# A change to a kernel

A Trainium2 kernel in raw Bass. Each change is traced through the code before it is run; then its result is given, and at the end why.

## The inputs

From the reference program:

~~~python
kernel_name = 'mk_xattn_ffn_d1_seqx_r4_c2f571'
~~~

The reference program's inputs, by name, type and shape:

~~~text
x: float32 [8, 512, 512]
ctx_2048: float32 [8, 64, 512]
itok_Sx4_0_63: int32 [512, 4]
L0_xattn_desc_router: float32 [64, 512]
L0_xattn_W_q: float32 [512, 512]
L0_xattn_b_q: float32 [512]
L0_ffn_Wg: float32 [8, 512]
L0_ffn_W1: float32 [1792, 512]
L0_ffn_W2: float32 [512, 1792]
L0_ffn_W3: float32 [1792, 512]
L0_ffn_A1: float32 [8, 32, 512]
L0_ffn_B1: float32 [8, 1792, 32]
L0_ffn_A2: float32 [8, 32, 1792]
L0_ffn_B2: float32 [8, 512, 32]
L0_ffn_A3: float32 [8, 32, 512]
L0_ffn_B3: float32 [8, 1792, 32]
~~~

## The kernel

This version passes the check below. Parts that the changes do not touch are left out, as marked.

~~~python
import concourse.bass as bass
from concourse import mybir
from contextlib import ExitStack
P = 128
B, S, H, F = 8, 512, 512, 1792
N, TOK = 64, 4
E, R = 8, 32
ER = E * R
KC = H // P
TT = S // P
FC = F // P
PAIRS = FC // 2
# ... lines 13 to 21 left out
NCLASS = 6
WIDE = 3
AREA = B * S
C_HOT, C_FOLD, C_PAIR = 0, 2 * E, 3 * E
C_RW, C_RS, C_NB, C_ID = 3 * E + 2, 3 * E + 4, 3 * E + 5, 3 * E + 6
TABLE = 32
UPB, DNB, LORA = 2 * KC * P, H, 2 * 2 * P
RING = 5
# ... lines 30 to 68 left out
def dp_a(b, t):
    return t if b == 0 else dp_pair(b - 1, PAIRS - 1) - a_tiles(b) + t
def dp_a_last(b):
    return dp_a(b, a_tiles(b) - 1)
DP_LATE = dp_a(1, 0)
def dp_bank(k):
    if 4 <= k < DP_LATE:
        return k % 2
    return k % 3 if k < 4 else (k - DP_LATE) % 3
DP_FREE_AT = [max([q + 1 for q in range(k) if dp_bank(q) == dp_bank(k)], default=0) for k in range(DP_AT[-1])]
# ... lines 79 to 112 left out
EX = E + 1
# ... lines 114 to 133 left out
def stack(m):
    return [slice(x * P // 2, (x + 1) * P // 2) for x in (m, 1 - m)]
# ... lines 136 to 143 left out
def build(nc, io, out):
# ... lines 145 to 150 left out
    hot_scr, rw_scr = dram("hot_scr", (B, C_RW, S), bf16), dram("rw_scr", (B, 2, S))
    with ExitStack() as ctx:
# ... lines 153 to 161 left out
        A_sel = sb("A_sel", [P, 2, 2, KC, 2, P], f32r)
# ... lines 163 to 165 left out
        xn, xs = pair("xn", [P, H]), sb("xs", [P, KC, S])
        sel_t, hot_t = sb("sel_t", [TABLE, S]), sb("hot_t", [TABLE, S], bf16)
# ... lines 168 to 175 left out
        with ExitStack() as early:
# ... lines 177 to 191 left out
            xs_f, sc_t = fr("xs_f", [P, KC, S]), fr("sc_t", [P, S])
            sc, oh = fr("sc", [P, TT, N]), fr("oh", [P, 2, TT, N])
            wd, wd_t = fr("wd", [P, TT, N]), fr("wd_t", [N, S])
            ssq_a, ssq_b = fr("ssq_a", [P, B, TT]), fr("ssq_b", [P, B, TT])
            v_a, ln_a, nt_a = fr("v_a", [P, B, TT]), fr("ln_a", [P, B, TT]), fr("nt_a", [P, B, TT])
            v_b, ln_b, nt_b = fr("v_b", [P, B, TT]), fr("ln_b", [P, B, TT]), fr("nt_b", [P, B, TT])
            rs_a = fr("rs_a", [P, B, TT])
            top_a, ix_a, ixf_a = fr("top_a", [P, TT, 8]), fr("ix_a", [P, TT, 8], u32), fr("ixf_a", [P, TT, 2])
            top_b, ix_b, eix = fr("top_b", [P, TT, 8]), fr("ix_b", [P, TT, 8], u32), fr("eix", [P, B * TT, 2])
            gp_a, eg_a = fr("gp_a", [P, B, TT]), fr("eg_a", [P, B, TT])
            gp_b, eg_b = fr("gp_b", [P, B, TT]), fr("eg_b", [P, B, TT])
            den, w_two = fr("den", [P, TT, 1]), fr("w_two", [P, TT, 2])
            xg, lg = fr("xg", [P, B, TT, EX]), fr("lg", [P, TT, EX])
            MOST = 4 * TT
            ee, hh, cls = fr("ee", [P, TT, 2]), fr("hh", [P, TT, 5]), fr("cls", [P, TT, 1])
            ee_p, hh_p, cls_p = fr("ee_p", [P, MOST, 2]), fr("hh_p", [P, MOST, 5]), fr("cls_p", [P, MOST, 1])
            pf_p = [fr(f"pf_p{x}", [P, PAD + MOST, NCLASS]) for x in range(2)]
            sw, gden, gw = fr("sw", [P, B * TT, 1]), fr("gden", [P, MOST, 1]), fr("gw", [P, MOST, 2])
            dw = fr("dw", [P, MOST, 1])
            c3 = [fr(f"c3_{g}", [P, PAD + group_of(g)[1], NCLASS]) for g in range(len(GROUPS))]
            pf = [fr(f"pf{x}", [P, PAD + TT, NCLASS]) for x in range(2)]
            m2 = fr("m2", [P, B * TT + 1, NCLASS])
            rank, pos = fr("rank", [P, MOST, NCLASS]), fr("pos", [P, MOST])
            pos_u = fr("pos_u", [P, B * TT], u32)
            cnt, over6, over3 = fr("cnt", [P, NCLASS]), fr("over6", [P, NCLASS, 3]), fr("over3", [P, WIDE, 5])
            part6, part3 = fr("part6", [P, NCLASS, NCLASS, 3]), fr("part3", [P, WIDE, WIDE, 5])
            sum6, sum3 = fr("sum6", [P, NCLASS + 1]), fr("sum3", [P, WIDE + 1])
            took6, took3 = fr("took6", [P, NCLASS]), fr("took3", [P, WIDE, 1])
            left6, left3 = fr("left6", [P, WIDE, 2]), fr("left3", [P, WIDE, 1])
            base6, rest3, short3 = fr("base6", [P, WIDE, 2]), fr("rest3", [P, WIDE, 1]), fr("short3", [P, WIDE, 1])
            swap, at_left = fr("swap", [P, 1]), fr("at_left", [P, MIXED * TT])
            lens, rows6, step = fr("lens", [P, WIDE, 2]), fr("rows6", [P, WIDE, 2]), fr("step", [P, NCLASS, NCLASS])
            ends, jump, jumps = fr("ends", [P, NCLASS + 1]), fr("jump", [P, NCLASS + 1]), fr("jumps", [P, NCLASS])
            past, moved = fr("past", [P, PURE * TT, NCLASS]), fr("moved", [P, PURE * TT])
            odd = fr("odd", [P, FINE, 5])
            iota_set, iota_exp, iota_cls = fr("iota_set", [P, N]), fr("iota_exp", [P, E]), fr("iota_cls", [P, NCLASS])
            area_at = fr("area_at", [P, NCLASS])
            tri, ones = fr("tri", [P, P]), fr("ones", [P, P])
            at_mixed = fr("at_mixed", [P, MIXED * TT])
            at_pure, pure_no = fr("at_pure", [P, PURE * TT]), fr("pure_no", [P, PURE])
            lim, lim_e = fr("lim", [P, 5]), fr("lim_e", [P, 5])
            upto, alt = fr("upto", [P, NCLASS, NCLASS, 5]), fr("alt", [P, NCLASS])
        natural.close()
        upl_semi, dnl_semi = pair("upl_semi", [P, 2, 2, P], f32r), pair("dnl_semi", [P, 2, P], f32r)
        def up_tile(j, t):
            return upl_semi[j][:, :, :, :] if t == 2 else upl[j][:, t, :, :, :]
        def dn_base(b, g, j):
            if ending(b, g):
                return A_sel[:, 0, j, :, :, :].rearrange("p k s c -> p (k s c)").rearrange("p (s c) -> p s c", s=2)
            return dnb[j][:, :, :]
        def s_words(b, c):
            j = c % 2
            if ending(b, c // 2):
                return am_hi[:, 0, j, 1, :], am_lo[:, 0, j, 1, :]
            return s_hi[j][:, :], s_lo[j][:, :]
        def dn_tile(j, t):
            return dnl_semi[j][:, :, :] if t == 2 else dnl[j][:, t, :, :]
        upb.append(sb("upb1", [P, 2, 2, H], f32r))
        upl.append(sb("upl1", [P, 2, 2, 2, P], f32r))
        dnb, dnl = pair("dnb", [P, 2, DNB], f32r), pair("dnl", [P, 2, 2, P], f32r)
        xt_hi, xt_lo = sb("xt_hi", [P, KC, S], f32r), sb("xt_lo", [P, KC, S], f32r)
        am_hi, am_lo = sb("am_hi", [P, 2, 2, 2, S], f32r), sb("am_lo", [P, 2, 2, 2, S], f32r)
        mask = pair("mask", [P, 2, 2, S], bf16)
        rw = sb("rw", [P, 2, S])
        gate0, gate1 = pair("gate0_", [P, S]), pair("gate1_", [P, S])
        p_hi, p_lo = pair("p_hi", [P, S], f32r), pair("p_lo", [P, S], f32r)
        q_hi, q_lo = pair("q_hi", [P, S], f32r), pair("q_lo", [P, S], f32r)
        s_hi, s_lo = pair("s_hi", [P, S], f32r), pair("s_lo", [P, S], f32r)
        s_raw = sb("s_raw", [P, S])
        acc.append(sb("acc1", [P, TT, H]))
        g_acc = sb("g_acc", [P, 2, 2, S])
        def a_nat(m, a):
            return row[3][:, m * 2 + a, :]
        def up_from(c):
            return row[0][:, :, :].rearrange("p i c -> p (i c)")[:, 0:UPB + LORA] if c == 1 else up_nat
        def dn_from(c):
            return row[1][:, :, :].rearrange("p i c -> p (i c)")[:, 0:DNB + ER] if c == 1 else dn_nat
        def b2_nat(k):
            return row[4][:, :, :].rearrange("p i c -> p (i c)")[:, k * ER:(k + 1) * ER]
        xA, xA2, xB, xB2 = bank("xA"), bank("xA2"), bank("xB"), bank("xB2")
        dp = [bank(f"dp{i}") for i in range(3)]
        fb = bank("fb")
        pt, p_sc, p_tok, p_wd, p_misc = (xA, xA2, xB, xB2), dp[0], dp[1], dp[2], fb
        small_bank = (xA, xA2, xB, xB2)
        rank_bank = (p_misc, p_misc, p_sc, p_tok)
        def w_bank(u):
            return fb if u == 4 else dp[2]
        turn_bank = (dp[0], dp[1], dp[2], dp[0])
        consts, desc_in, wq_in, tok_in = sem("consts"), sem("desc_in"), sem("wq_in"), sem("tok_in")
        a_in, b2_in, wg_in, ctx_in_s = sem("a_in"), sem("b2_in"), sem("wg_in"), sem("ctx_loaded")
        x_in = [sem(f"x_in{r}") for r in range(RING)]
        desc_ready, desc_done = sem("desc_ready"), sem("desc_done")
        sw_ready, sw_done, sum_ready, sum_done = sem("sw_ready"), sem("sw_done"), sem("sum_ready"), sem("sum_done")
        ctx_ready, ctx_done, cw_ready, cw_done = sem("ctx_ready"), sem("ctx_done"), sem("cw_ready"), sem("cw_done")
        order, order_z = sem("order"), sem("order_z")
        sq, ln_done = sem("sq"), sem("ln_done")
        ve_a, ve_b, rs_a_s, rs_b_s = sem("ve_a"), sem("ve_b"), sem("rs_a_done"), sem("rs_b_done")
        bias_used, rank_read = sem("bias_used"), sem("rank_read")
        rows_ready, rows_done = sem("rows_ready"), sem("rows_done")
        sct_ready, sct_done, tok_ready, tok_done = sem("sct_ready"), sem("sct_done"), sem("tok_ready"), sem("tok_done")
        gap_a, gap_b, eg_a_s, eg_b_s = sem("gap_a"), sem("gap_b"), sem("eg_a_done"), sem("eg_b_done")
        wd_done, wdt_ready, wdt_done = sem("wd_done"), sem("wdt_ready"), sem("wdt_done")
        mix_ready, x1_done, cwg_ready, cwg_done = sem("mix_ready"), sem("x1_done"), sem("cwg_ready"), sem("cwg_done")
        m2_done, rank_ready, pos_done, scat = sem("m2_done"), sem("rank_ready"), sem("pos_done"), sem("scat")
        cnt_ready, idx_done = sem("cnt_ready"), sem("idx_done")
        small_t, small_hi, small_lo = sem("small_t"), sem("small_hi"), sem("small_lo")
        up_nat_in, dn_nat_in, up_one_in, dn_one_in = sem("up_nat_in"), sem("dn_nat_in"), sem("up_one_in"), sem("dn_one_in")
        wt_ready, whi, wlo = sem("wt_ready"), sem("whi"), sem("wlo")
        ab_out = sem("ab_out")
        up_out = [sem(f"up_out{j}") for j in range(2)]
        dn_out = [sem(f"dn_out{j}") for j in range(2)]
        w1_in, w3_in = [sem(f"w1_in{j}") for j in range(2)], [sem(f"w3_in{j}") for j in range(2)]
        upl_in = [sem(f"upl_in{j}") for j in range(2)]
        dn_in = [sem(f"dn_in{j}") for j in range(2)]
        as_in, bs_in = sem("as_in"), sem("bs_in")
        tab_first, got_first = [sem(f"tab_first{i}") for i in range(TT)], [sem(f"got_first{i}") for i in range(TT)]
        ids_first = sem("ids_first")
        got, tab_in, ids_done, xr_done = sem("got"), sem("tab_in"), sem("ids_done"), sem("xr_done")
        xst_ready, xst_done = sem("xst_ready"), sem("xst_done")
        selt_ready, selt_done = sem("selt_ready"), sem("selt_done")
        x1_out, cls_zero = sem("x1_out"), sem("cls_zero")
        spread_made, mask_made, mask_taken = sem("spread_made"), sem("mask_made"), sem("mask_taken")
        plan_consts, eix_done, class_step = sem("plan_consts"), sem("eix_done"), sem("class_step")
        hot_out, rw_out, mask_in, rw_in = sem("hot_out"), sem("rw_out"), sem("mask_in"), sem("rw_in")
        xt_hi_done, xt_ready = sem("xt_hi_done"), sem("xt_ready")
        dp_ready, dp_free = sem("dp_ready"), sem("dp_free")
        am_raw, amh, am_low = sem("am_raw"), sem("amh"), sem("am_low")
        x1base, x3base, seed1, seed3 = sem("x1base"), sem("x3base"), sem("seed1"), sem("seed3")
        x1a, x1b, x3a, x3b = sem("x1a"), sem("x1b"), sem("x3a"), sem("x3b")
        silu0, silu1 = sem("silu0"), sem("silu1")
        gate, p_done, q_done, s_done = sem("gate"), sem("p_done"), sem("q_done"), sem("s_done")
        ph, qh, sh, sl = sem("ph"), sem("qh"), sem("sh"), sem("sl")
        g_prod, g_done, gh, gl = sem("g_prod"), sem("g_done"), sem("gh"), sem("gl")
        y_out = sem("y_out")
        block = ctx.enter_context(nc.Block())
        xr = io["x"].rearrange("b (i p) h -> b p i h", p=P)
        out_rows = out.rearrange("b s h -> (b s) h")
        @block.sync
        def _(sp):
            def load_x(b):
                r = b % RING
                if b >= RING:
                    sp.wait_ge(x1_out, 16 * (b - RING + 1))
                    sp.wait_ge(sq, squares_b_at(b - RING))
                for i in range(TT):
                    sp.dma_start(row[r][:, i, :], xr[b, :, i, :]).then_inc(x_in[r], 16)
            def load_up_nat(c):
                rows, up_nat = slice(c * P, (c + 1) * P), up_from(c)
                for name, col in (("W1", 0), ("W3", H)):
                    sp.dma_start(up_nat[:, col:col + H], io[name][rows, :]).then_inc(up_one_in if c == 1 else up_nat_in, 16)
                for name, col in (("B1", 2 * H), ("B3", 2 * H + ER)):
                    sp.dma_start(up_nat[:, col:col + ER].rearrange("p (e r) -> p e r", e=E),
                                 io[name][:, rows, :].rearrange("e f r -> f e r")).then_inc(up_one_in if c == 1 else up_nat_in, 16)
            def load_dn_nat(c):
                rows, dn_nat = slice(c * P, (c + 1) * P), dn_from(c)
                sp.dma_start(dn_nat[:, 0:H].rearrange("p (k f) -> p k f", k=KC),
                             io["W2"][:, rows].rearrange("(k p) f -> p k f", p=P)).then_inc(dn_one_in if c == 1 else dn_nat_in, 16)
                sp.dma_start(dn_nat[:, H:H + ER].rearrange("p (a f) -> p a f", a=2),
                             io["A2"].rearrange("e r f -> (e r) f")[:, rows].rearrange("(a p) f -> p a f", p=P))\
                  .then_inc(dn_one_in if c == 1 else dn_nat_in, 16)
            def flat(t):
                return t.bitcast(f32)
            def store_up(c):
                j = c % 2
                sp.wait_ge(wlo, w_up_ready(c))
                sp.dma_start(upb_scr[c, :, :], flat(upb[j][:, :, :, :]).rearrange("p m s c -> p (m s c)"))\
                  .then_inc(up_out[j], 16)
                sp.dma_start(upl_scr[c, :, :, :].rearrange("t p x -> p t x"),
                             flat(upl[j][:, :, :, :, :]).rearrange("p t m s c -> p t (m s c)"))\
                  .then_inc(up_out[j], 16)
            def store_dn(c):
# ... lines 363 to 407 left out
            def load_dn(b, g):
                sp.wait_ge(dp_ready, dp_o(b, g - 1, 0 if ending(b, g) else TT) if g else DP_AT[b])
# ... lines 410 to 420 left out
            def load_selected(b):
                if MIXED <= b + 1 < B:
                    sp.wait_ge(ab_out, 64)
                    sp.wait_ge(dp_ready, dp_a_last(b) + 1)
                    for s in range(2):
                        to = flat(A_sel[:, s, :, :, :, :])
# ... lines 427 to 435 left out
                if b >= MIXED:
                    sp.wait_ge(dp_ready, DP_AT[b])
# ... lines 438 to 456 left out
            for b in range(B):
                sp.wait_ge(x1_done, TT * (b + 1))
                sp.dma_start(x1_scr[b * S:(b + 1) * S, :].rearrange("(i p) h -> p i h", p=P), row[b % RING][:, :, :])\
# ... lines 460 to 479 left out
            for x in range(2):
                sp.dma_start(a_scr[x, :, :], flat(A_sel[:, x, :, :, :, :]).rearrange("p m k s c -> p (m k s c)"))\
# ... lines 482 to 515 left out
        def _(pool):
            def scatter_rows(g, some):
# ... lines 518 to 521 left out
                for k in (first + i for i in some):
# ... lines 523 to 532 left out
            def classes(g):
                k, n = group_of(g)
                every = slice(k, k + n)
# ... lines 536 to 602 left out
            def load_masks(b):
# ... lines 604 to 606 left out
                for s in range(2):
                    for t in range(2):
                        at = (s * E + t * HALF) if b < MIXED else (2 * E + s * HALF)
                        if fine(b) and s == 0 and t < tiles(b):
                            for w in range(2):
                                src = hot_scr[b, C_PAIR:C_PAIR + 2, :]
                                pool.dma_start(mask[b % 2][w * P // 2:(w + 1) * P // 2, 0, 0, :],
                                               src.unsqueeze(1).to_broadcast([2, R, S])).then_inc(mask_in, 16)
                        elif t < tiles(b):
                            src = hot_scr[b, at:at + HALF, :]
                            pool.dma_start(mask[b % 2][:, s, t, :],
                                           src.unsqueeze(1).to_broadcast([HALF, R, S])).then_inc(mask_in, 16)
            def store_table(b):
                pool.wait_ge(selt_done, 2 * b + 2)
# ... lines 621 to 666 left out
            pool.iota(lim[:, :], pattern=[[S, 5]], base=S, channel_multiplier=0,
# ... lines 668 to 709 left out
        def _(pe):
            def product(dst, operands, start):
                passes = []
                for x in operands:
                    if len(x) == 4:
                        lh, ll, rh, rl = x
                        passes += [(lh, rh), (lh, rl), (ll, rh)]
                    else:
                        passes += [x]
                for y, (lhs, rhs) in enumerate(passes):
                    mm = pe.matmul(dst, lhs, rhs, start=start and y == 0, stop=y == len(passes) - 1,
                                   skip_group_check=True)
                return mm
            def rows_front(b):
                pe.wait_ge(x_in[b % RING], 64 * (b // RING + 1))
                for i in range(TT):
# ... lines 726 to 729 left out
                    for k in range(KC):
                        mm = pe.transpose(pt[i][:, k * P:(k + 1) * P], row[b % RING][:, i, k * P:(k + 1) * P],
                                          ident[:, :])
                    mm.then_inc(rows_ready, 1)
            def scores(b):
                for x in range(2):
# ... lines 736 to 738 left out
                    c = slice(x * 2 * P, (x + 1) * 2 * P)
                    for k in range(KC):
                        mm = pe.matmul(p_sc[:, c], w_score[:, k, :], xs_f[:, k, c], start=(k == 0), stop=(k == KC - 1))
                mm.then_inc(sct_ready, 1)
            def scores_back(b):
# ... lines 744 to 746 left out
                for i in range(TT):
                    mm = pe.transpose(p_tok[:, i * P:(i + 1) * P], sc_t[:, i * P:(i + 1) * P], ident[:, :])
                mm.then_inc(tok_ready, 1)
            def weights_front(b):
# ... lines 751 to 753 left out
                for i in range(TT):
                    mm = pe.transpose(p_wd[0:N, i * P:(i + 1) * P], wd[:, i, :], ident[:, :])
                mm.then_inc(wdt_ready, 1)
# ... lines 757 to 763 left out
            def turn_context():
                pe.wait_ge(ctx_in_s, 16)
                pe.wait_ge(rows_done, TT)
                for k in range(KC):
                    for b in range(B):
                        mm = pe.transpose(pt[k][:, b * N:(b + 1) * N], ctx_in[:, b, k * P:(k + 1) * P],
                                          ident[0:N, 0:N])
                    mm.then_inc(ctx_ready, 1)
            def context_products():
                for b in range(B):
                    for k in range(KC):
                        mm = pe.matmul(p_misc[0:N, b * EX:(b + 1) * EX], ctx_t[:, k, b * N:(b + 1) * N],
                                       w_score[:, k, N:WS], start=(k == 0), stop=(k == KC - 1))
                mm.then_inc(cw_ready, 1)
            def mixture_logits(b):
# ... lines 779 to 784 left out
                for i in range(TT):
                    mm = pe.matmul(p_misc[:, i * EX:(i + 1) * EX], wd_t[:, i * P:(i + 1) * P],
                                   cw[:, b * EX:(b + 1) * EX], start=True, stop=True)
                mm.then_inc(cwg_ready, 1)
            def ranks(g):
# ... lines 790 to 797 left out
                dst = rank_bank[g][:, P:P + n * NCLASS]
                pe.matmul(dst, tri[:, :], c3[g][:, PAD:PAD + n, :], start=True, stop=False)
                pe.matmul(dst, ones[:, :], m2[:, first:first + n, :], start=False, stop=True).then_inc(rank_ready, 1)
# ... lines 801 to 806 left out
            for k in range(KC):
                mm = pe.transpose(p_misc[:, 384 + k * E:384 + (k + 1) * E], wg_nat[:, k * P:(k + 1) * P],
                                  ident[0:E, 0:E])
            mm.then_inc(desc_ready, 1)
# ... lines 811 to 816 left out
            for k in range(KC):
                mm = pe.matmul(p_tok[:, 0:N], bq_wide[:, k, :], desc_t[:, k, :], start=(k == 0), stop=(k == KC - 1))
            mm.then_inc(sw_ready, 1)
            rows_front(0)
            pe.wait_ge(sw_done, 1)
            for k in range(KC):
                mm = pe.matmul(p_wd[:, 0:N + E], ones[:, :], w_score[:, k, 0:N + E], start=(k == 0),
                               stop=(k == KC - 1))
            mm.then_inc(sum_ready, 1)
# ... lines 826 to 848 left out
            for u in range(4):
                x, m = u // 2, u % 2
                pe.wait_ge(x1_done, TT * B)
                for k in range(KC):
                    mm = pe.transpose(small_bank[u % 4][:, k * P:(k + 1) * P], a_nat(m, x)[:, k * P:(k + 1) * P],
                                      ident[:, :])
                mm.then_inc(small_t, 1)
            pe.wait_ge(b2_in, 64)
            for x in range(2):
                pe.wait_ge(small_lo, x + 1)
                for k in range(KC):
                    mm = pe.transpose(small_bank[x][:, k * P:(k + 1) * P], b2_nat(k)[:, x * P:(x + 1) * P],
                                      ident[:, :])
                mm.then_inc(small_t, 1)
            def piece(c, u, dst):
                if u == 2:
                    cols = [2 * H + m * ER + t * P for t in range(2) for m in range(2)]
                else:
                    at = H if u in (1, 4) else 0
                    cols = [at + q * P for q in range(W_WIDTH[u] // P)]
                src = up_from(c) if u < 3 else dn_from(c)
                for n, q in enumerate(cols):
                    mm = pe.transpose(dst[:, n * P:(n + 1) * P], src[:, q:q + P], ident[:, :])
                mm.then_inc(wt_ready, 1)
            for n, (c, u) in enumerate(W_ORDER[:W_FIRST]):
                if c == 1:
                    pe.wait_ge(up_one_in if u < 3 else dn_one_in, 64 if u < 3 else 32)
                else:
                    pe.wait_ge(up_nat_in if u < 3 else dn_nat_in, 64 if u < 3 else 32)
                if n < 4:
                    pe.wait_ge(small_lo, 3 + n)
                else:
                    pe.wait_ge(wlo, n - 3)
                piece(c, u, small_bank[(2 + n) % 4])
            def weights_at(b, c, u):
                if b or not stands(c, u):
                    return
                if u == 4 and 6 <= c <= 9:
                    pe.wait_ge(xst_done, TT + c - 5)
                elif u == 4 and c in (2, 10):
                    pe.wait_ge(selt_done, 4 if c == 10 else 2)
                if W_FREE[c, u]:
                    pe.wait_ge(wlo, W_FREE[c, u])
                elif u == 0:
                    pe.wait_ge(dp_free, 3)
                if u < 3:
                    pe.wait_ge(up_nat_in, 64 * (c + 1))
                else:
                    pe.wait_ge(dn_nat_in, 32 * c)
                piece(made_in(c, u), u, w_bank(u))
            def turn_rows(b, i, dst):
                pe.wait_ge(xr_done, TT * b + (i + 1))
                for k in range(KC):
                    mm = pe.transpose(dst[:, k * P:(k + 1) * P], xn[i % 2][:, k * P:(k + 1) * P], ident[:, :])
                mm.then_inc(xst_ready, 1)
            def turn_table(b):
                if b:
                    pe.wait_ge(tab_in, 16 * TT * b)
                for i in range(TT):
                    if b == 0:
                        pe.wait_ge(tab_first[i], 16)
                    mm = pe.transpose(fb[0:TABLE, i * P:(i + 1) * P], tab[b % 2][:, i, :], ident[:, :])
                mm.then_inc(selt_ready, 1)
            def base(j, m):
                return [(upb[j][:, m, 0, k * P:(k + 1) * P], upb[j][:, m, 1, k * P:(k + 1) * P],
                         xt_hi[:, k, :], xt_lo[:, k, :]) for k in range(KC)]
            def lora(b, j, m, s):
                if fine(b) and s == 0:
                    return [(upl[j][:, 0, m, w, :], am_hi[:, m, 0, 0, :]) for w in range(2)]
                many = sum(x == s for x, _ in parts(b)) > 1
                return [(up_tile(j, t)[:, m, 0, :], up_tile(j, t)[:, m, 1, :], am_hi[:, m, s, t if many else 0, :],
                         am_lo[:, m, s, t if many else 0, :]) for x, t in parts(b) if x == s]
            def dp_tile(k):
                if DP_FREE_AT[k]:
                    pe.wait_ge(dp_free, DP_FREE_AT[k])
                if k == DP_LATE + 2:
                    pe.wait_ge(wlo, w_piece(FC - 1, 3) + 1)
                return dp[dp_bank(k)]
            def a_tile(b, t):
                dst = dp_tile(dp_a(b, t))
                m, x = (t // 2, min(t, 1)) if fine(b) else (t // 2, t % 2)
                if b >= MIXED:
                    pe.wait_ge(as_in, 16 * selected_at(b))
                for k in range(KC):
                    if t == 0:
                        pe.wait_ge(xt_ready, b * KC + (k + 1) if b else TT)
# ... lines 935 to 940 stand in the diff
                        pe.wait_ge(dn_in[j], 16 * ((b - 1) * PAIRS + g + 1 + dn_loads_at(b, g + 1)))
                    else:
                        pe.wait_ge(wlo, w_dn_ready(2 * g + j))
                pe.wait_ge(sl, b * FC + 2 * g + 2)
            def down_g(b, g):
                k = dp_pair(b, g)
                for s, t in parts(b):
                    hi, lo = (q_hi, q_lo) if s else (p_hi, p_lo)
                    dst = dp_tile(k)
                    if fine(b) and s == 0:
                        ops = [(dnl[j][:, 0, 0, :], x[:, :]) for j in range(2) for x in (hi[j], lo[j])]
                    else:
                        ops = [(dn_tile(j, t)[:, 0, :], dn_tile(j, t)[:, 1, :], hi[j][:, :], lo[j][:, :])
                               for j in range(2)]
                    product(dst[:, :], ops, True).then_inc(dp_ready, 1)
                    k += 1
            def down_o(b, g, i):
                dst = dp_tile(dp_o(b, g, i))
                c = slice(i * P, (i + 1) * P)
                ops = []
                for j in range(2):
                    (hi, lo), w = s_words(b, 2 * g + j), dn_base(b, g, j)
                    ops.append((hi[:, c], lo[:, c], w[:, 0, :], w[:, 1, :]))
                return product(dst[:, :], ops, True)
            def finish_o(b, i):
                c = slice(i * P, (i + 1) * P)
                dst = dp[dp_bank(dp_o(b, PAIRS - 1, i))]
                product(dst[:, :], [(p_hi[x][:, c], p_lo[x][:, c], B2_sel[:, x, 0, :], B2_sel[:, x, 1, :])
                                    for x in range(2)], False).then_inc(dp_ready, 1)
            def down_os(b, g):
                for i in range(TT):
                    down_o(b, g, i).then_inc(dp_ready, 1)
            def down(b, g):
                down_inputs(b, g)
                down_g(b, g)
                down_os(b, g)
            def prepare_next(b, c):
                if b == B:
                    return
                if 6 <= c <= 9:
                    i = c - 6
                    pe.wait_ge(xst_done, TT * b + i)
                    if i == 0:
                        pe.wait_ge(selt_done, 2 * b)
                    if b == 1:
                        pe.wait_ge(wlo, w_dn_ready(c - 1))
                    turn_rows(b, i, fb)
                elif c == 10:
                    pe.wait_ge(xst_done, TT * b + TT)
                    if b == 1:
                        pe.wait_ge(wlo, w_dn_ready(c - 1))
                    turn_table(b)
            def x1_base(b, c):
                n, j = b * FC + c, c % 2
                if b:
                    pe.wait_ge(w1_in[j], 16 * ((b - 1) * PAIRS + c // 2 + 1))
                else:
                    pe.wait_ge(wlo, w_up_ready(c))
                if n:
                    pe.wait_ge(silu0, n)
                product(xA[:, :], base(j, 0), True).then_inc(x1base, 1)
            def chunk(b, c):
                n, j = b * FC + c, c % 2
                loads = (b - 1) * PAIRS + c // 2 + 1
                if c or not begun(b):
                    x1_base(b, c)
                weights_at(b, c, 0)
                if b:
                    pe.wait_ge(w3_in[j], 16 * loads)
                if n:
                    pe.wait_ge(p_done, n)
                product(xB[:, :], base(j, 1), True).then_inc(x3base, 1)
                weights_at(b, c, 1)
                if c == FC - 1 and late(b):
                    down_inputs(b, PAIRS - 2)
                    down_g(b, PAIRS - 2)
                    if b < B - 1:
                        down_os(b, PAIRS - 2)
                if c == 0:
                    pe.wait_ge(dp_free, dp_a_last(b) + 1)
                if b:
                    pe.wait_ge(upl_in[j], 16 * up_loads_at(b, c // 2 + 1))
                pe.wait_ge(seed1, n + 1)
                product(xA[:, :], lora(b, j, 0, 0), False).then_inc(x1a, 1)
                product(xA2[:, :], lora(b, j, 0, 1), False).then_inc(x1b, 1)
                weights_at(b, c, 2)
                prepare_next(b + 1, c)
                pe.wait_ge(seed3, n + 1)
                product(xB[:, :], lora(b, j, 1, 0), False).then_inc(x3a, 1)
                product(xB2[:, :], lora(b, j, 1, 1), False).then_inc(x3b, 1)
                if down_in(b, c) is not None:
                    down(b, down_in(b, c))
                elif (b, c) == (B - 1, FC - 1):
                    down_os(b, PAIRS - 2)
                weights_at(b, c, 3)
                weights_at(b, c, 4)
            turn_table(0)
            pe.wait_ge(spread_made, 3)
            pe.wait_ge(selt_done, 1)
            pe.wait_ge(wlo, W_FIRST)
            for x in range(4):
                pe.matmul(small_bank[x][:, :], spread[:, x, :], hot_t[0:2 * E, :], start=True, stop=True)\
                  .then_inc(mask_made, 1)
            for i in range(TT):
# ... lines 1045 to 1052 stand in the diff
                    chunk(b, c)
                if b < B - 1:
                    for t in range(a_tiles(b + 1)):
                        a_tile(b + 1, t)
                down_inputs(b, PAIRS - 1)
                down_g(b, PAIRS - 1)
                for i in range(3):
                    down_o(b, PAIRS - 1, i)
                if begun(b + 1):
                    x1_base(b + 1, 0)
                pe.wait_ge(gl, 2 * (b + 1))
                if b >= MIXED:
                    pe.wait_ge(bs_in, 16 * selected_at(b))
                for i in range(3):
                    finish_o(b, i)
                down_o(b, PAIRS - 1, 3)
                finish_o(b, 3)
        @block.scalar
        def _(act):
            squared, logs = [0], [0]
            def squares(src, out):
                n = squared[0]
                if n >= 4:
                    act.wait_ge(sq, n - 3)
                act.activation(junk[n % 4][:, :], src, ACT.Square, accum_out=out).then_inc(sq, 1)
                squared[0] += 1
            def squares_a(b, some):
                act.wait_ge(x_in[b % RING], 64 * (b // RING + 1))
                for i in some:
                    squares(row[b % RING][:, i, :], ssq_a[:, b, i:i + 1])
            def squares_b(b):
                for i in range(TT):
                    act.wait_ge(x1_done, TT * b + (i + 1))
                    squares(row[b % RING][:, i, :], ssq_b[:, b, i:i + 1])
            def inverse_root(b, v, ln, rs, ready, done):
                act.wait_ge(ready, b + 1)
                act.activation(ln[:, b, :], v[:, b, :], ACT.Ln).then_inc(ln_done, 1)
                logs[0] += 1
                act.wait_ge(ln_done, logs[0])
                act.activation(rs, ln[:, b, :], ACT.Exp, scale=-0.5).then_inc(done, 1)
            def take_rows(b, some):
                if b:
                    act.wait_ge(sct_ready, b)
                for i in some:
                    act.wait_ge(rows_ready, TT * b + (i + 1))
                    act.activation(xs_f[:, :, i * P:(i + 1) * P], pt[i][:, :].rearrange("p (k t) -> p k t", k=KC),
                                   ACT.Copy).then_inc(rows_done, 1)
            def take_scores(b):
                act.wait_ge(sct_ready, b + 1)
                if b:
                    act.wait_ge(tok_ready, b)
                act.activation(sc_t[:, :], p_sc[:, :], ACT.Copy).then_inc(sct_done, 1)
            def expo(b, gp, eg, ready, done, scale):
                act.wait_ge(ready, b + 1)
                act.activation(eg[:, b, :], gp[:, b, :], ACT.Exp, scale=scale).then_inc(done, 1)
            def take_weights(b):
                act.wait_ge(wdt_ready, b + 1)
                if b:
                    act.wait_ge(cwg_ready, b)
                act.activation(wd_t[:, :], p_wd[0:N, :], ACT.Copy).then_inc(wdt_done, 1)
            act.dma_start(desc_nat[:, :], io["desc"]).then_inc(desc_in, 16)
            act.dma_start(bq_nat[:, :], io["b_q"].rearrange("(k p) -> k p", p=P)).then_inc(desc_in, 16)
            act.dma_start(wg_nat[:, :], io["Wg"]).then_inc(wg_in, 16)
            act.dma_start(tok_i[:, :, :], io["tok"].rearrange("(i p) k -> p i k", p=P)).then_inc(tok_in, 16)
            act.preload_act_table_set("natural_log_exp_and_others")
            squares_a(0, range(TT))
            take_rows(0, range(TT))
            take_scores(0)
            for k in range(KC):
                act.wait_ge(ctx_ready, k + 1)
                act.activation(ctx_t[:, k, :], pt[k][:, :], ACT.Copy).then_inc(ctx_done, 1)
            squares_a(1, (0, 1))
            inverse_root(0, v_a, ln_a, rs_a[:, 0, :], ve_a, rs_a_s)
            take_rows(1, range(TT))
            expo(0, gp_a, eg_a, gap_a, eg_a_s, SCALE)
            squares_a(1, (2, 3))
            take_scores(1)
            for b in range(B):
                take_weights(b)
                if b < B - 1:
# ... lines 1133 to 1149 left out
            for u in range(4):
                x, m = u // 2, u % 2
                act.wait_ge(small_t, u + 1)
                act.activation(A_sel[:, x, m, :, 0, :], small_bank[u][:, :].rearrange("p (k c) -> p k c", k=KC),
# ... lines 1154 to 1157 left out
            def piece_hi(n, c, u, src):
# ... lines 1159 to 1162 left out
                if u < 2:
                    dst, s = upb[j][:, u, 0, :], src[:, 0:H]
                elif u == 2:
                    dst = upl[j][:, :, :, 0, :].rearrange("p t m c -> p (t m) c")
                    s = src[:, :].rearrange("p (x c) -> p x c", c=P)
                elif u == 3:
                    dst, s = dnb[j][:, 0, :], src[:, 0:DNB]
                else:
                    dst, s = dnl[j][:, :, 0, :], src[:, 0:ER].rearrange("p (t c) -> p t c", t=2)
                act.activation(dst, s, ACT.Copy).then_inc(whi, 1)
# ... lines 1173 to 1186 left out
            def take_turned(b, i, src):
                act.wait_ge(xst_ready, TT * b + (i + 1))
                if i == 0 and b:
                    act.wait_ge(xt_ready, KC * b)
                act.activation(xs[:, :, i * P:(i + 1) * P], src[:, :].rearrange("p (k t) -> p k t", k=KC), ACT.Copy)\
                   .then_inc(xst_done, 1)
            def take_table(b):
# ... lines 1194 to 1199 left out
                act.activation(hot_t[:, :], fb[0:TABLE, :], ACT.Copy).then_inc(selt_done, 1)
                act.activation(sel_t[:, :], fb[0:TABLE, :], ACT.Copy).then_inc(selt_done, 1)
            def xt_split(b):
                for k in range(KC):
                    act.activation(xt_hi[:, k, :], xs[:, k, :], ACT.Copy).then_inc(xt_hi_done, 1)
            def masked_hi(b):
                for n, (t, m, s, x) in enumerate(masked_units(b)):
                    act.wait_ge(am_raw, UNIT_AT[b] + n + 1)
                    if fine(b):
                        rows = stack(m)[0] if s == 0 else slice(None)
# ... lines 1210 to 1213 left out
            def highs(b, c):
# ... lines 1215 to 1217 left out
                if j == 0 and (g >= 0 or b):
                    act.wait_ge(dp_ready, dp_o(b, g, 0) if g >= 0 else DP_AT[b])
# ... lines 1220 to 1225 left out
                if j == 0 and g >= 0 and not ending(b, c // 2):
                    act.wait_ge(dp_ready, dp_o(b, g, TT - 1) + 1)
                act.activation(s_words(b, c)[0], s_raw[:, :], ACT.Copy).then_inc(sh, 1)
            def prepare_next(b, c):
# ... lines 1230 to 1234 left out
                elif 6 <= c <= 9:
                    take_turned(b, c - 6, fb)
# ... lines 1237 to 1275 left out
            for i in range(TT):
                act.wait_ge(xst_ready, i + 1)
                act.activation(xt_hi[:, :, i * P:(i + 1) * P], turn_bank[i][:, :].rearrange("p (k t) -> p k t", k=KC),
# ... lines 1279 to 1291 left out
        def _(v):
# ... lines 1293 to 1383 left out
            def classes(g):
                k, n = group_of(g)
                every = slice(k, k + n)
# ... lines 1387 to 1416 left out
            def slot_weights(g):
                k, n = group_of(g)
                every = slice(k, k + n)
# ... lines 1420 to 1443 left out
            def running(src, n, limit, part, dst):
# ... lines 1445 to 1447 left out
                link(v.tensor_reduce(dst[:, 1:n + 1], part[:, :, :, :].rearrange("p a b m -> p a (b m)"), axis=AXIS.X,
                                     op=ALU.add))
                link(v.tensor_scalar(dst[:, 1:n + 1], dst[:, 1:n + 1], float(limit), None, ALU.min))
# ... lines 1451 to 1465 left out
            def plan():
# ... lines 1467 to 1472 left out
                link(v.scalar_tensor_tensor(flat6(left6), took6[:, :], -float(S), cnt[:, :], ALU.mult, ALU.add))
# ... lines 1474 to 1477 left out
                v.scalar_tensor_tensor(flat6(base6), took6[:, :], float(S), area_at[:, :], ALU.mult, ALU.add)
                link(v.tensor_tensor(took3[:, :, 0], sum3[:, 1:WIDE + 1], sum3[:, 0:WIDE], ALU.subtract))
                link(v.scalar_tensor_tensor(short3[:, :, :], took3[:, :, :], -float(S), left6[:, :, 0:1], ALU.mult, ALU.add))
                v.tensor_scalar(lens[:, :, 0:1], short3[:, :, :], 0.0, None, ALU.max)
                v.tensor_scalar(short3[:, :, :], short3[:, :, :], -1.0, 0.0, ALU.mult, ALU.max)
                v.scalar_tensor_tensor(rows6[:, :, 0:1], took3[:, :, :], float(S), base6[:, :, 0:1], ALU.mult, ALU.add)
                link(v.scalar_tensor_tensor(rest3[:, :, :], took3[:, :, :], -float(S), left3[:, :, :], ALU.mult, ALU.add))
# ... lines 1485 to 1487 left out
                v.tensor_scalar(swap[:, :], ends[:, 4:5], float(S), float(S), ALU.is_ge, ALU.mult)
# ... lines 1489 to 1493 left out
            def plan_pure():
                v.tensor_scalar(rest3[:, :, :], took3[:, :, :], float(S), None, ALU.mult)
                link(v.scalar_tensor_tensor(lens[:, :, 0:1], took3[:, :, :], float(S), left6[:, :, 0:1], ALU.mult, ALU.min))
# ... lines 1497 to 1504 left out
            def plan_fine():
                v.tensor_copy(flat6(rows6), area_at[:, :])
                link(v.tensor_scalar(flat6(lens), took6[:, :], float(S), None, ALU.mult))
# ... lines 1508 to 1561 left out
            def small_lo_part(u):
                v.wait_ge(small_hi, u + 1)
                if u < 4:
                    at = (slice(None), u // 2, u % 2)
                    h, lo = A_sel[at + (slice(None), 0)], A_sel[at + (slice(None), 1)]
# ... lines 1567 to 1594 left out
            def xt_low(b, k):
                v.wait_ge(xt_hi_done, (b - 1) * KC + (k + 1))
                v.tensor_tensor(xt_lo[:, k, :], xs[:, k, :], xt_hi[:, k, :].bitcast(f32), ALU.subtract)\
                 .then_inc(xt_ready, 1)
            def masked_fine(b):
                def raw(t, many):
                    v.wait_ge(dp_ready, dp_a(b, t) + 1)
                    v.tensor_tensor(xn[t % 2][:, :], dp[dp_bank(dp_a(b, t))][:, :], mask[b % 2][:, min(t, 1), 0, :],
# ... lines 1603 to 1617 left out
                v.wait_ge(dp_free, dp_a(b, 0) + 1)
# ... lines 1619 to 1621 left out
            def masked(b):
                units = masked_units(b)
                def low(n):
                    t, m, s, x = units[n]
                    at = (slice(None), m, s, 0 if b == SEMI and s == 0 else x)
# ... lines 1627 to 1634 left out
                for n, (t, m, s, x) in enumerate(units):
                    src = dp[dp_bank(dp_a(b, t))]
                    v.wait_ge(dp_ready, dp_a(b, t) + 1)
                    if n >= 2 and last_of_tile(units, n - 2):
                        v.wait_ge(dp_free, dp_a(b, units[n - 2][0]) + 1)
# ... lines 1640 to 1656 left out
            def g_adds(b, g):
                for x in range(len(parts(b))):
                    k = dp_pair(b, g) + x
                    v.wait_ge(dp_ready, k + 1)
                    if g:
                        ins = v.tensor_tensor(g_cell(b, x), dp[dp_bank(k)][:, :], g_cell(b, x), ALU.add)
                    else:
                        ins = v.tensor_copy(g_cell(b, x), dp[dp_bank(k)][:, :])
                    ins.then_inc(dp_free, 1)
            def out_add(b, g, i):
                k = dp_o(b, g, i)
                v.wait_ge(dp_ready, k + 1)
                to = acc[b % 2][:, i, :]
                v.tensor_tensor(to, dp[dp_bank(k)][:, :], to, ALU.add).then_inc(dp_free, 1)
# ... lines 1671 to 1742 left out
            for i in range(TT):
                v.wait_ge(xst_done, i + 1)
                at = (slice(None), slice(None), slice(i * P, (i + 1) * P))
                v.tensor_tensor(xt_lo[at], turn_bank[i][:, :].rearrange("p (k t) -> p k t", k=KC),
                                xt_hi[at].bitcast(f32), ALU.subtract).then_inc(xt_ready, 1)
# ... lines 1748 to 1785 left out
def kernel(**inputs):
# ... lines 1787 to 1796 left out
    out = nc.dram_tensor("out_0", (B, S, H), _mybir.dt.float32, kind="ExternalOutput").ap()
# ... lines 1798 to 1800 left out
~~~

## The check

Each version is built for the chip and then run in the instruction-level simulator with its race detector on. The run must end, and the outputs must be finite and agree with the reference within bounds. A version can fail by a data race, a semaphore race, a deadlock, NaN or inf, wrong values, a read of memory that it has not written, or a refusal by the build. The simulator fills memory that was never written with NaN and refuses most reads of bytes that still belong to an earlier tile. The race detector takes semaphore waits and drains, with what follows from them, as order. Queue order serves between TensorE's matmuls and transposes, except in the row-tile case below; on another engine it does not order a compute instruction's write after an earlier compute instruction's read, whatever the distance. It also counts as data races, when nothing orders them, two engines on one PSUM bank and 32-partition quadrant, reads included; two matmuls from different row tiles of one tiling mode into one bank and quadrant; and two Pool instructions in which different Q7 cores both read or both write the same 16 partitions, the cores being counted from each operand's start partition. A wait on an engine's compute instruction covers its earlier compute instructions. Most reads of SBUF or PSUM bytes last written under another tensor's name are refused, padding included.

## Change 1, to the kernel above

~~~diff
--- before.py
+++ after.py
@@ -935,6 +935,16 @@
                     mm = product(dst[:, :], [(A_sel[:, x, m, k, 0, :], A_sel[:, x, m, k, 1, :], xt_hi[:, k, :],
                                               xt_lo[:, k, :])], k == 0)
                 mm.then_inc(dp_ready, 1)
+            def first_a_half(t, h):
+                dst = dp_tile(dp_a(0, t)) if h == 0 else dp[dp_bank(dp_a(0, t))]
+                m, x, c = t // 2, t % 2, slice(h * S // 2, (h + 1) * S // 2)
+                if t == 0:
+                    pe.wait_ge(xt_ready, (h + 1) * TT // 2)
+                for k in range(KC):
+                    mm = product(dst[:, c], [(A_sel[:, x, m, k, 0, :], A_sel[:, x, m, k, 1, :], xt_hi[:, k, c],
+                                              xt_lo[:, k, c])], k == 0)
+                if h:
+                    mm.then_inc(dp_ready, 1)
             def down_inputs(b, g):
                 for j in range(2):
                     if b:
@@ -1045,8 +1055,10 @@
                 if i == 3:
                     pe.wait_ge(xt_ready, 1)
                 turn_rows(0, i, turn_bank[i])
-            for t in range(4):
-                a_tile(0, t)
+            for some in ((0, 1, 2), (3,)):
+                for h in range(2):
+                    for t in some:
+                        first_a_half(t, h)
             pe.wait_ge(mask_taken, 4)
             for b in range(B):
                 for c in range(FC):
~~~

### Trace

1. The hunks, in order.
 - Hunk 1 adds `first_a_half(t, h)` on the tensor queue. It writes `dst[:, c]`, a 256-column half of one `dp` bank, reads `A_sel` and columns `c` of `xt_hi` and `xt_lo`, waits on `xt_ready` only when `t == 0`, and increments `dp_ready` only when `h == 1`.
 - Hunk 2 replaces the four calls `a_tile(0, t)` by halves in the order (t,h) = (0,0), (1,0), (2,0), (0,1), (1,1), (2,1), (3,0), (3,1).

2. Banks and slots. `dp_a(0, t)` is `t`, and `dp_bank` gives `k % 3` for `k < 4`, so t = 0, 1, 2, 3 use dp[0], dp[1], dp[2], dp[0]. `DP_FREE_AT` is 0 for k = 0, 1, 2, since no earlier k has the same bank, and 1 for k = 3. So `dp_tile` waits for nothing on the first three tiles, and for `dp_free >= 1` at (3,0). The other wait in it, at `k == DP_LATE + 2`, does not concern these k, because `DP_LATE = dp_a(1, 0)` lies beyond k = 0 to 3.

3. Counts of `dp_ready`. (0,1), (1,1), (2,1), (3,1) increment it once each, in that order, reaching 1, 2, 3, 4. That is what `masked` expects with `dp_a(b, t) + 1`. The Trainium skill's page on TensorE says matmuls complete in program order, so the increment on the last pass of the second half also covers the first half. Could (3,0) wait for a `dp_free` that never comes? Tiles 0 and 1 are published at (0,1) and (1,1), before (3,0), so the vector reader can run and free dp[0]. No cycle follows from the new order.

4. Accumulation flags. `product` passes `start=start and y == 0`, so k = 0 opens the half and k = 1 to 3 add. The half (t,1) opens a second group in the same bank after (t,0) has ended. The Trainium skill's PSUM page says such a start clears the bank's bits and leaves the data; the first half is never added to again, so its 256 sums survive. Between (0,0) and (0,1) only dp[1] and dp[2] are touched. This question closes.

5. Operands of the halves. For h = 0, `c` is columns 0 to 255, which are rows i = 0 and i = 1 of the four 128-column pieces. On the vector queue the loop `for i in range(TT)` writes `xt_lo[at]` and increments `xt_ready` once per i, after `v.wait_ge(xst_done, i + 1)`, which stands behind the scalar write of `xt_hi`. For h = 0 the wait is `(0 + 1) * 4 // 2` = 2, so columns 0 to 255 of both are written. For h = 1 it is 4, so columns 256 to 511 are too. (3,0) and (3,1) come after that wait. The reads of the operands are in order, and the widths match: 256 moving columns, within one bank. All reads use the names under which the bytes were written.

6. What do the destination banks hold when h = 0 runs? The statement just before is `turn_rows(0, i, turn_bank[i])`, with `turn_bank = (dp[0], dp[1], dp[2], dp[0])`. So:
 - i = 0 fills dp[0], i = 1 fills dp[1], i = 2 fills dp[2];
 - i = 3 fills dp[0] again, after `pe.wait_ge(xt_ready, 1)`, when i = 0 has been read.
 Each fill is four transposes over all 512 columns, and is then read twice: by the scalar engine (`act.activation(xt_hi[:, :, ...], turn_bank[i][:, :]...)` after `xst_ready >= i + 1`) and by the vector engine (`v.tensor_tensor(xt_lo[at], turn_bank[i][:, :]..., ...)`), whose increment makes `xt_ready` i + 1.
 The replaced `a_tile(0, 0)` waited for `TT`, that is 4, so all four readings were over before any `dp` bank was overwritten. The new wait at (0,0) is for 2.

7. Trip (0,0) by hand. After `turn_rows(0, 3, dp[0])` the tensor queue has issued the four transposes and an increment of `xst_ready` to 4. It then waits for `xt_ready >= 2`, which covers the readers of i = 0 and 1 only. It writes dp[0][:, 0:256] with a start. The readers of i = 3 also take all of dp[0]: the scalar engine waits only for `xst_ready >= 4`, the vector engine then for `xst_done >= 4`. Is there any wait by the tensor engine on either? `xt_ready >= 4` stands first at (0,1), after the write; `dp_tile(0)` waits for nothing. Queue order places the transposes before the matmul, but not the foreign reads. So the write of dp[0] is ordered against neither reader: the row piece i = 3 can be overwritten before it is read, and two engines can be on that bank and quadrant at once, which the skill's PSUM page names as a collision.

8. Trip (2,0). It writes dp[2][:, 0:256], which holds the transposed i = 2. Its readers end at `xt_ready` = 3. The last wait is still 2, so the same fault stands here. Trip (1,0) writes dp[1], whose readers ended at `xt_ready` = 2, and is in order.

9. Do the other waits help? `turn_rows` waits on `xr_done`, but even its last wait, the one for i = 3, covers neither reader of i = 2 nor of i = 3. The `xt_ready >= 1` before i = 3 is weaker than 2. No other line stands between the turning loop and the new loop in the printed hunk.

10. Weighing. Flags, counts, operands and the publication of the tiles hold. The write of dp[0] at (0,0), and of dp[2] at (2,0), lies beside reads by the scalar and vector engines that nothing orders; the first exists on every schedule as an unordered pair. Overwritten rows would also give wrong values, but the race detector meets the pair of accesses at the start of that. The forecast is a data race on PSUM.

Verdict before the run: it fails with a data race (chance of passing: 3 in 100).

### Result

The version failed with a data race.

~~~text
PsumBankConflict: PSUM bank conflict (core 0): Activation READ(dp0) and the earlier PE WRITE(dp0) both use PSUM bank 4, partitions 0-31, and nothing orders them: the earlier instruction is PE instruction #522 and engine Activation is only synchronized with PE instructions through #510.
Prior Instruction I-4848 :  PE Matmult out=[dt.float32@dp0_set:[[512, 128], [1, 256]]] in=[dt.float32r@xt_hi_set+1536:[[2048, 128], [1, 256]], dt.float32r@A_sel_set+896:[[4096, 128], [1, 128]]] start_tensor_calc=False stop_tensor_calc=True tile_size=(128, 128) tile_position=(0, 0) 
Current Instruction I-14124 : ACT Activation wait:S[xst_ready]>=4 out=[dt.float32r@xt_hi_set+384:[[2048, 128], [512, 4], [1, 128]]] in=[dt.float32@dp0_set:[[512, 128], [1, 512]], 0, 1, 0] func=ActivationFunctionType.Copy  update:S[xst_done]++1
~~~

## Trying a fix

Step 7 found it: PE #522 is the twelfth pass of (0,0), Activation is synchronized only through #510, and its `xst_ready` >= 4 read of dp0 is unordered. Step 8 adds dp[2]. Each first half needs its own bank's readers counted; waiting per tile, with tile 0 last, keeps early starts.

~~~diff
--- before.py
+++ after.py
@@ -939,6 +939,6 @@
                 dst = dp_tile(dp_a(0, t)) if h == 0 else dp[dp_bank(dp_a(0, t))]
                 m, x, c = t // 2, t % 2, slice(h * S // 2, (h + 1) * S // 2)
-                if t == 0:
-                    pe.wait_ge(xt_ready, (h + 1) * TT // 2)
+                if h == 0:
+                    pe.wait_ge(xt_ready, (TT, 2, 3, TT)[t])
                 for k in range(KC):
                     mm = product(dst[:, c], [(A_sel[:, x, m, k, 0, :], A_sel[:, x, m, k, 1, :], xt_hi[:, k, c],
@@ -1056,8 +1056,6 @@
                     pe.wait_ge(xt_ready, 1)
                 turn_rows(0, i, turn_bank[i])
-            for some in ((0, 1, 2), (3,)):
-                for h in range(2):
-                    for t in some:
-                        first_a_half(t, h)
+            for t, h in ((1, 0), (2, 0), (0, 0), (0, 1), (1, 1), (2, 1), (3, 0), (3, 1)):
+                first_a_half(t, h)
             pe.wait_ge(mask_taken, 4)
             for b in range(B):
~~~

dp[1] is overwritten after `xt_ready` 2, dp[2] after 3, dp[0] after 4, so both readers of each bank have finished, and every second half follows the wait for 4. `dp_ready` still counts tiles 0 to 3 in order, and all turns are issued before these waits, so no cycle arises. Two groups in one bank resemble `scores`. The small remaining risk is a dependence in left-out lines. Chance of passing: 93 in 100.

The patched version passed the check.

The run confirms that the eight halves in the new order pass the check; the patched version was not run on a chip. The patch cures the fault by order: waits of 2, 3 and 4 stand before the first writes to dp[1], dp[2] and dp[0]. It gives up the early start of tile 0, so only tiles 1 and 2 start before `xt_ready` 4. The `TT` for t = 3 adds no order. The dp[2] wait was not tested alone.

## Why change 1 failed

The waits ahead of a product that starts early must cover the last readers of the bank that it overwrites as well as the operands that it reads. The operands of a first half need `xt_ready` 2, but `turn_bank` makes the banks dp[1], dp[2] and dp[0] free at 2, 3 and 4. Before the change, `a_tile(0, 0)` waited for `TT` ahead of every A tile, which covered all three.

A chip would be harmed: the write can replace rows not yet read, and the Trainium skill's PSUM page reports a hardware error and wrong reads when TensorE writes a bank and quadrant that another engine reads at the same time.

The trace in hindsight. The forecast was right, and step 7 decided it. The message confirms the ScalarE reader; the VectorE reader of the same rows and the dp[2] case of step 8 are not in the message, though the code supports both. The patched version has neither fault: its first halves wait for 2, 3 and 4, each the count that its bank needs. Recounted for the failing version: waits 2 and 4, banks 0, 1, 2, 0, `dp_ready` 1 to 4; these hold. Step 5 takes the order of the `xt_hi` writes from the printed `xst_done` wait, though the end of that scalar statement is left out; the message shows its `xst_done` increment.

To carry over. When a full wait is split so that part of a product starts early, check the wait against the last readers of the bank it writes as well as the operands it reads, above all where a bank ring reuses its first bank for the last piece.
